# A change to a kernel

A Trainium2 kernel in raw Bass. Each change is traced through the code before it is run; then its result is given, and at the end why.

## The inputs

The reference program's inputs, by name, type and shape:

~~~text
x: float32 [64, 256, 256]
ctx_768: float32 [64, 120, 192]
L0_xattn_Wq: float32 [256, 256]
L0_xattn_Wk: float32 [192, 256]
L0_xattn_Wv: float32 [192, 256]
L0_xattn_Wo: float32 [256, 256]
L0_xattn_bo: float32 [256]
L0_ffn_ln1_g: float32 [256]
L0_ffn_ln1_b: float32 [256]
L0_ffn_w1: float32 [1024, 256]
L0_ffn_b1: float32 [1024]
L0_ffn_ln2_g: float32 [1024]
L0_ffn_ln2_b: float32 [1024]
L0_ffn_w2: float32 [256, 1024]
L0_ffn_b2: float32 [256]
~~~

## The kernel

This version passes the check below. Parts that the changes do not touch are left out, as marked.

~~~python
from contextlib import ExitStack
import numpy as np
import concourse.bass as bass
from concourse import mybir
P = 128
ALU = mybir.AluOpType
ACT = mybir.ActivationFunctionType
AX = mybir.AxisListType
F32 = mybir.dt.float32
F16 = mybir.dt.float16
BF16 = mybir.dt.bfloat16
HEADS = 8
LN_EPS = 1e-5
QMAX = 127.0
CLIP = 1e-5
MAGIC = 12582912.0
def live(b, n):
    return not isinstance(b, int) or 0 <= b < n
def after(eng, sem, count):
    if not (isinstance(count, int) and count <= 0):
        eng.wait_ge(sem, count)
def steps(eng, first, last, skew_first, skew_last, body):
    for i in range(first, skew_first):
        body(i, i % 2)
    with eng.Fori(skew_first, skew_last - 1, 2) as i:
        for p in range(2):
            body(i + p, p)
    for i in range(skew_last, last):
        body(i, i % 2)
def xattn_ffn(nc, x, ctx_kv, wq, wk, wv, wo, bo, ln1_g, ln1_b, w1, b1, ln2_g, ln2_b, w2, b2, out):
    NB, ROWS, D = x.shape
    _, KV, DC = ctx_kv.shape
    F = w1.shape[0]
    T = ROWS // P
    C = D // P
    CP = DC // 2
    FC = F // P
    HD = D // HEADS
    HC = HEADS // C
    SCALE = float(HD) ** -0.5
    TERMS = 3 * HD
    STACK = TERMS + 2
    NBIAS = 6
    with ExitStack() as ctx:
        def sb(name, shape, dt=F32, scope=ctx):
            return scope.enter_context(nc.sbuf_tensor(name, shape, dt))
        def sem(name):
            return ctx.enter_context(nc.semaphore(name))
        bank = [ctx.enter_context(nc.psum_tensor(f"bank{n}", [P, 512], F32)) for n in range(4)]
        pair_a = ctx.enter_context(nc.psum_tensor("pair_a", [P, 2, 512], F32))
        pair_b = ctx.enter_context(nc.psum_tensor("pair_b", [P, 2, 512], F32))
        ident = sb("ident", [P, P])
        ident_h = sb("ident_h", [P, P], F16)
        ident_b = sb("ident_b", [P, P], BF16)
# ... lines 55 to 61 left out
        bo_bc = sb("bo_bc", [P, D])
        neg_half = sb("neg_half", [P, 2 * T])
        neg_one = sb("neg_one", [P, 2 * T])
        w1_t = sb("w1_t", [P, C, F], BF16)
        w2_t = sb("w2_t", [P, FC, D], BF16)
        w_mean = sb("w_mean", [P, 2])
        dq_w = sb("dq_w", [P, 2])
        inv_dq1 = sb("inv_dq1", [P, 1])
        bias_mov = sb("bias_mov", [T * NBIAS, T, F], BF16)
# ... lines 71 to 73 left out
        g2_bc = sb("g2_bc", [P, F])
        b2n_bc = sb("b2n_bc", [P, F])
        q_max = sb("q_max", [P, T])
        eps_t = sb("eps_t", [P, T])
        hq = sb("hq", [P, NB, T, D], BF16)
        h_dq = sb("h_dq", [P, NB, T])
        bias_row = sb("bias_row", [P, NB, T, NBIAS], BF16)
        prep_mem = ctx.enter_context(ExitStack())
# ... lines 82 to 87 left out
        b1_row = sb("b1_row", [1, F], scope=prep_mem)
        b1_res = sb("b1_res", [1, F], scope=prep_mem)
        b1_part = sb("b1_part", [1, 3, F], BF16, scope=prep_mem)
# ... lines 91 to 93 left out
        rows_load = sem("rows_load")
# ... lines 95 to 100 left out
        s_b1 = sem("s_b1")
# ... lines 102 to 104 left out
        pool_chain = sem("pool_chain")
# ... lines 106 to 147 left out
        xr_loaded = [sem(f"xr_loaded{p}") for p in range(2)]
        x1_stored = [sem(f"x1_stored{p}") for p in range(2)]
        xr_done = sem("xr_done")
# ... lines 151 to 153 left out
        res_loaded = [sem(f"res_loaded{p}") for p in range(2)]
# ... lines 155 to 166 left out
        N_CONST = 5 + C
        with nc.Block() as block:
            @block.sync
            def _(sp):
                for dst, src in (
                    (wq_sb[:, :, :], wq.rearrange("(c p) n -> p c n", p=P)),
                    (wk_sb[:, :, :], wk.rearrange("(c p) n -> p c n", p=CP)),
                    (wv_sb[:, :, :], wv.rearrange("(c p) n -> p c n", p=CP)),
                    (wo_sb[:, :, :], wo.rearrange("(c p) n -> p c n", p=P)),
                    (bo_bc[:, :], bo.rearrange("(a n) -> a n", a=1).to_broadcast([P, D])),
                ):
                    sp.dma_start(dst, src).then_inc(s_load, 16)
                for dst, src in (
                    (w1_raw[:, :, :], w1.rearrange("(c p) n -> p c n", p=P)),
                    (w2_raw[:, :, :], w2.rearrange("(c p) n -> p c n", p=P)),
                    (b1_row[:, :], b1.rearrange("(a n) -> a n", a=1)),
                ):
                    sp.dma_start(dst, src).then_inc(w_load, 16)
                for dst, src in ((g1_bc, ln1_g), (b1n_bc, ln1_b), (g2_bc, ln2_g), (b2n_bc, ln2_b), (b2_bc, b2)):
                    n = src.shape[0]
                    sp.dma_start(dst[:, :], src.rearrange("(a n) -> a n", a=1).to_broadcast([P, n])).then_inc(rows_load, 16)
                sp.wait_ge(s_load, 16 * 5)
            @block.gpsimd
            def _(pool):
                n = 0
                for m in (ident, ident_h, ident_b):
                    pool.memset(m[:, :], 0.0).then_inc(s_id, 1)
                    n += 1
                    pool.wait_ge(s_id, n)
                    pool.affine_select(out=m[:, :], in_=m[:, :], compare_op=ALU.not_equal, fill=1.0,
                                       base=0, pattern=[[-1, P]], channel_multiplier=1).then_inc(s_id, 1)
                    n += 1
                pool.memset(eps_t[:, :], LN_EPS).then_inc(s_const, 1)
                pool.memset(q_max[:, :], QMAX).then_inc(s_const, 1)
                pool.memset(neg_half[:, :], -0.5).then_inc(s_const, 1)
                pool.memset(neg_one[:, :], -1.0).then_inc(s_const, 1)
                pool.memset(spread[:, :, :], 0.0).then_inc(s_id, 1)
                n += 1
                for c in range(C):
                    for j in range(HC):
                        pool.wait_ge(s_id, n)
                        v = spread[:, c, 32 * j:32 * j + 32]
                        pool.affine_select(out=v, in_=v, compare_op=ALU.not_equal, fill=1.0,
                                           base=-(32 * j + 16 * c), pattern=[[0, 32]],
                                           channel_multiplier=1).then_inc(s_id, 1)
                        n += 1
                pool.wait_ge(s_id, n)
            @block.vector
            def _(dve):
                dve.memset(ones[:, :], 1.0).then_inc(s_const, 1)
                dve.memset(sum_sel[:, :, :], 0.0).then_inc(s_sel, 1)
                dve.wait_ge(s_sel, 1)
                for c in range(C):
                    dve.memset(sum_sel[:, c, 16 * c:16 * c + 16], 1.0).then_inc(s_const, 1)
        with nc.Block() as block:
            @block.sync
            def _(sp):
                sp.wait_ge(s_b1, 5)
                for t in range(T):
                    for n, part in enumerate((0, 1, 2, 0, 1, 0)):
                        r = t * NBIAS + n
                        sp.dma_start(bias_mov[r:r + 1, t, :], b1_part[0:1, part, :]).then_inc(rows_load, 16)
                sp.wait_ge(rows_load, 16 * (5 + T * NBIAS))
            @block.vector
            def _(dve):
                dve.memset(bias_mov[:, :, :], 0.0).then_inc(s_b1, 1)
                dve.wait_ge(w_load, 16 * 3)
                dve.tensor_copy(b1_part[:, 0, :], b1_row[:, :]).then_inc(s_b1, 1)
                dve.wait_ge(s_b1, 2)
                dve.tensor_tensor(b1_res[:, :], b1_row[:, :], b1_part[:, 0, :], ALU.subtract).then_inc(s_b1, 1)
                dve.wait_ge(s_b1, 3)
                dve.tensor_copy(b1_part[:, 1, :], b1_res[:, :]).then_inc(s_b1, 1)
                dve.wait_ge(s_b1, 4)
                dve.tensor_tensor(b1_part[:, 2, :], b1_res[:, :], b1_part[:, 1, :], ALU.subtract).then_inc(s_b1, 1)
                for m, w in enumerate((w1_raw, w2_raw)):
                    dve.tensor_reduce(w_abs[:, m:m + 1], w[:, :, :], AX.XY, ALU.add,
                                      apply_absolute_value=True).then_inc(s_prep, 1)
                dve.wait_ge(s_wtr, 1)
                dve.tensor_scalar(w_mean[:, :], bank[0][:, 0:2], 1.0 / (F * D), CLIP, ALU.mult, ALU.max).then_inc(s_prep, 1)
                dve.wait_ge(s_prep, 3)
                dve.reciprocal(w_inv[:, :], w_mean[:, :]).then_inc(s_prep, 1)
                dve.tensor_scalar(dq_w[:, :], w_mean[:, :], 1.0 / QMAX, None, ALU.mult).then_inc(s_prep, 1)
                dve.wait_ge(s_prep, 5)
                dve.tensor_scalar(inv_dq1[:, :], w_inv[:, 0:1], QMAX, None, ALU.mult).then_inc(s_prep, 1)
                for m, (w, wt) in enumerate(((w1_raw, w1_q), (w2_raw, w2_q))):
                    dve.tensor_scalar(w[:, :, :], w[:, :, :], w_inv[:, m:m + 1], MAGIC, ALU.mult, ALU.add).then_inc(s_prep, 1)
                    dve.wait_ge(s_prep, 7 + 3 * m)
                    dve.tensor_scalar(w[:, :, :], w[:, :, :], MAGIC, 1.0, ALU.subtract, ALU.min).then_inc(s_prep, 1)
                    dve.wait_ge(s_prep, 8 + 3 * m)
                    dve.tensor_scalar(wt[:, :, :], w[:, :, :], -1.0, None, ALU.max).then_inc(s_prep, 1)
                n = 0
                for c in range(C):
                    n += 1
                    dve.wait_ge(s_wtr, n + 1)
                    dve.tensor_copy(w1_t[:, c, :], bank[n % 2][:, :].bitcast(BF16)).then_inc(s_wcp, 1)
                for g in range(2):
                    n += 1
                    dve.wait_ge(s_wtr, n + 1)
                    dve.tensor_copy(w2_t[:, 4 * g:4 * g + 4, :].rearrange("p f n -> p (f n)"),
                                    bank[n % 2][:, :].bitcast(BF16)).then_inc(s_wcp, 1)
            @block.tensor
            def _(pe):
                pe.wait_ge(s_prep, 2)
                pe.matmul(bank[0][:, 0:2], ones[:, :], w_abs[:, :], start=True, stop=True).then_inc(s_wtr, 1)
                pe.wait_ge(s_prep, 12)
                n = 0
                for c in range(C):
                    n += 1
                    if n > 2:
                        pe.wait_ge(s_wcp, n - 2)
                    for f in range(FC):
                        mm = pe.transpose(bank[n % 2][:, 64 * f:64 * f + 64].bitcast(BF16),
                                          w1_q[:, f, c * P:(c + 1) * P], ident_b[:, :])
                    mm.then_inc(s_wtr, 1)
                for g in range(2):
                    n += 1
                    pe.wait_ge(s_wcp, n - 2)
                    for f in range(4):
                        for c in range(C):
                            o = 64 * (2 * f + c)
                            mm = pe.transpose(bank[n % 2][:, o:o + 64].bitcast(BF16),
                                              w2_q[:, c, (4 * g + f) * P:(4 * g + f + 1) * P], ident_b[:, :])
                    mm.then_inc(s_wtr, 1)
# ... lines 290 to 311 left out
        xr = sb("xr", [P, 2, T, D], scope=attn_mem)
# ... lines 313 to 331 left out
        A0, A1, L0, L1 = -5, NB + 3, 4, NB - 6
        def left(b):
            return min(b, NB) if isinstance(b, int) else b
        with nc.Block() as block:
            @block.sync
            def _(sp):
                def restack(b, p):
                    if isinstance(b, int) and b == 0:
                        sp.wait_ge(klo_done, 1)
                    else:
                        sp.wait_ge(max_done, (b - 1) * T + 1)
                    for n, (q, k) in enumerate(((0, 2), (1, 2), (0, 3))):
                        for j in range(HC):
                            sp.dma_start(stack[HD * n:HD * n + HD, p, :, j, :, :],
                                         parts[HD * j:HD * j + HD, p, q:k + 1:k - q, :, :]).then_inc(stacked[p], 16)
                def step(i, p):
                    if live(i + 2, NB):
                        restack(i + 2, p)
                    b = i - 2
                    if live(b, NB):
                        sp.wait_ge(xb_done, b + 1)
                        sp.dma_start(out[b].rearrange("(t p) n -> p t n", p=P), xb[:, p, :, :]).then_inc(x1_stored[p], 16)
                    if live(i, NB):
                        after(sp, h_centred, i - 1)
                        sp.dma_start(xr[:, p, :, :], x[i].rearrange("(t p) n -> p t n", p=P)).then_inc(xr_loaded[p], 16)
                sp.wait_ge(stack_ready, 4)
                steps(sp, A0, A1, L0, L1, step)
                for p in range(2):
                    sp.wait_ge(x1_stored[p], NB * 8)
            @block.gpsimd
            def _(pool):
                def load(b, p):
                    after(pool, xn_done, b - 1)
                    pool.dma_start(x_in[:, p, :, :], x[b].rearrange("(t p) n -> p t n", p=P)).then_inc(x_loaded[p], 16)
                def load_context(b, p):
                    after(pool, ctxt_ps, b - 1)
                    pool.dma_start(ctx_in[:, p, :], ctx_kv[b]).then_inc(ctx_loaded[p], 16)
                def prepare(b, p):
                    after(pool, xt_ps, b - 1)
                    pool.wait_ge(stats_done, b + 1)
                    pool.tensor_tensor(x_r[:, p, :], x_ve[:, p, :], neg_half[:, 0:T], ALU.pow).then_inc(pool_chain, 1)
                    pool.wait_ge(pool_chain, b * 3 + 1)
                    pool.tensor_tensor(x_mr[:, p, :], x_mv[:, p, :, 0], x_r[:, p, :], ALU.mult).then_inc(pool_chain, 1)
                    pool.wait_ge(pool_chain, b * 3 + 2)
                    pool.tensor_tensor(x_nmr[:, p, :], x_mr[:, p, :], neg_one[:, 0:T], ALU.mult).then_inc(pool_chain, 1)
                    pool.wait_ge(pool_chain, b * 3 + 3)
                    for t in range(T):
                        last = pool.tensor_scalar(xn[:, p, t, :], x_in[:, p, t, :], x_r[:, p, t:t + 1],
                                                  x_nmr[:, p, t:t + 1], ALU.mult, ALU.add)
                    last.then_inc(xn_done, 1)
                def step(i, p):
# ... lines 383 to 390 left out
                    b = i - 1
                    if live(b, NB):
                        pool.wait_ge(xr_loaded[q], (b - q) * 8 + 16)
                        for t in range(T):
                            last = pool.tensor_tensor(xr[:, q, t, :], xr[:, q, t, :], bo_bc[:, :], ALU.add)
                        last.then_inc(xr_done, 1)
                    if live(i + 5, NB):
                        load(i + 5, 1 - p)
                    if live(i + 4, NB):
                        prepare(i + 4, p)
# ... lines 401 to 731 left out
        bias_st = sb("bias_st", [T * NBIAS, 2, P], BF16)
        h_t = sb("h_t", [P, 2, C, ROWS], BF16)
        g = sb("g", [P, 2, T, F])
        g_sum = sb("g_sum", [P, 2, T])
        g_nm = sb("g_nm", [P, 2, T])
        g_dev = sb("g_dev", [P, F], BF16)
        g_ssq = sb("g_ssq", [P, 2, T])
        g_ve = sb("g_ve", [P, 2, T])
        g_r = sb("g_r", [P, 2, T])
        g_max = sb("g_max", [P, 2, T])
        g_clip = sb("g_clip", [P, 2, T])
        g_inv = sb("g_inv", [P, 2, T])
        g_qs = sb("g_qs", [P, 2, T])
        g_dq = sb("g_dq", [P, 2, T])
        g_t = sb("g_t", [P, T, FC, P], BF16)
        res = sb("res", [P, 2, T, D])
        ht_ps = sem("ht_ps")
        ht_done = sem("ht_done")
        biast_ps = sem("biast_ps")
        biast_done = sem("biast_done")
        u_ps = sem("u_ps")
        gelu_done = sem("gelu_done")
        gnm_done = sem("gnm_done")
        ssq_done = sem("ssq_done")
        gve_done = sem("gve_done")
        gr_done = sem("gr_done")
        g_chain = [sem(f"g_chain{t}") for t in range(T)]
        gqs_done = sem("gqs_done")
        g_scales = sem("g_scales")
        gdq_done = sem("gdq_done")
        gq_done = sem("gq_done")
        gt_ps = sem("gt_ps")
        gt_done = sem("gt_done")
        y2_ps = sem("y2_ps")
        out_done = sem("out_done")
        stored = [sem(f"stored{p}") for p in range(2)]
        ht_p = bank[0][:, 0:256].bitcast(BF16).rearrange("p (c n) -> p c n", c=C)
        biast_p = bank[1][0:T * NBIAS, 0:P]
        y2_p = [bank[2 + t][:, 0:D] for t in range(T)]
        u_p = pair_a
        gt_p = pair_b[:, :, :].rearrange("p g (f n) -> p (g f) n", n=P)
        A0, A1, L0, L1 = -2, NB + 1, 2, NB - 2
        with nc.Block() as block:
            @block.sync
            def _(sp):
                def step(i, p):
                    q = 1 - p
                    b = i - 1
                    if live(b, NB):
                        sp.wait_ge(out_done, b * T + T)
                        sp.dma_start(out[b].rearrange("(t p) n -> p t n", p=P), res[:, q, :, :]).then_inc(stored[q], 16)
                    if live(i, NB):
                        after(sp, stored[p], (i - p) * 8)
                        sp.dma_start(res[:, p, :, :], out[i].rearrange("(t p) n -> p t n", p=P)).then_inc(res_loaded[p], 16)
                steps(sp, A0, A1, L0, L1, step)
                for p in range(2):
                    sp.wait_ge(stored[p], NB * 8)
            @block.gpsimd
            def _(pool):
                def step(i, p):
                    q = 1 - p
                    def quantise(t):
                        pool.wait_ge(g_scales, i * T + t + 1)
                        pool.tensor_tensor(g_qs[:, p, t:t + 1], g_inv[:, p, t:t + 1], q_max[:, 0:1], ALU.mult).then_inc(gqs_done, 1)
                        pool.wait_ge(gqs_done, i * T + t + 1)
                        pool.tensor_tensor(g_dq[:, p, t:t + 1], g_clip[:, p, t:t + 1], dq_w[:, 1:2], ALU.mult).then_inc(gdq_done, 1)
                        pool.tensor_scalar(g[:, p, t, :], g[:, p, t, :], g_qs[:, p, t:t + 1], MAGIC,
                                           ALU.mult, ALU.add).then_inc(gq_done, 1)
                    if live(i, NB):
                        quantise(0)
                    b = i + 1
                    if live(b, NB):
                        pool.wait_ge(gve_done, b + 1)
                        pool.tensor_tensor(g_r[:, q, :], g_ve[:, q, :], neg_half[:, 0:T], ALU.pow).then_inc(gr_done, 1)
                    if live(i, NB):
                        quantise(1)
                steps(pool, A0, A1, L0, L1, step)
            @block.vector
            def _(dve):
                def step(i, p):
                    q = 1 - p
                    def centre(t):
                        dve.wait_ge(gr_done, i + 1)
                        dve.scalar_tensor_tensor(out=g[:, p, t, :], in0=g[:, p, t, :], scalar=g_nm[:, p, t:t + 1],
                                                 in1=g2_bc[:, :], op0=ALU.add, op1=ALU.mult).then_inc(g_chain[t], 1)
                    def scale(t):
                        dve.wait_ge(g_chain[t], i * 4 + 1)
                        dve.scalar_tensor_tensor(out=g[:, p, t, :], in0=g[:, p, t, :], scalar=g_r[:, p, t:t + 1],
                                                 in1=b2n_bc[:, :], op0=ALU.mult, op1=ALU.add).then_inc(g_chain[t], 1)
                    def magnitude(t):
                        dve.wait_ge(g_chain[t], i * 4 + 2)
                        dve.tensor_reduce(g_max[:, p, t:t + 1], g[:, p, t, :], AX.X, ALU.max,
                                          apply_absolute_value=True).then_inc(g_chain[t], 1)
                    def clip(t):
                        dve.wait_ge(g_chain[t], i * 4 + 3)
                        dve.tensor_scalar(g_clip[:, p, t:t + 1], g_max[:, p, t:t + 1], CLIP, None, ALU.max).then_inc(g_chain[t], 1)
                    def invert(t):
                        dve.wait_ge(g_chain[t], i * 4 + 4)
                        dve.reciprocal(g_inv[:, p, t:t + 1], g_clip[:, p, t:t + 1]).then_inc(g_scales, 1)
                    if live(i, NB):
                        centre(0)
                        scale(0)
                        magnitude(0)
                        centre(1)
                        clip(0)
                        invert(0)
                        scale(1)
                        magnitude(1)
                        clip(1)
                        invert(1)
                    b = i - 1
                    if live(b, NB):
                        dve.wait_ge(res_loaded[q], (b - q) * 8 + 16)
                        dve.wait_ge(gdq_done, b * T + T)
                        for t in range(T):
                            dve.wait_ge(y2_ps, b * T + t + 1)
                            dve.scalar_tensor_tensor(out=res[:, q, t, :], in0=y2_p[t], scalar=g_dq[:, q, t:t + 1],
                                                     in1=res[:, q, t, :], op0=ALU.mult, op1=ALU.add).then_inc(out_done, 1)
                steps(dve, A0, A1, L0, L1, step)
            @block.scalar
            def _(act):
                def step(i, p):
                    q = 1 - p
                    def gelu(b, q, t):
                        after(act, gt_ps, (b - 2) * T + t + 1)
                        act.wait_ge(u_ps, b * T + t + 1)
                        act.activation(g[:, q, t, :], u_p[:, :, :].rearrange("p a n -> p (a n)"), ACT.Gelu,
                                       scale=h_dq[:, b, t:t + 1], accum_out=g_sum[:, q, t:t + 1]).then_inc(gelu_done, 1)
                        act.wait_ge(gelu_done, b * T + t + 1)
                        act.activation(g_nm[:, q, t:t + 1], g_sum[:, q, t:t + 1], ACT.Copy, scale=-1.0 / F).then_inc(gnm_done, 1)
                    def squares(b, q, t):
                        act.wait_ge(gnm_done, b * T + t + 1)
                        if t:
                            act.wait_ge(ssq_done, b * T + t)
                        act.activation(g_dev[:, :], g[:, q, t, :], ACT.Square, bias=g_nm[:, q, t:t + 1],
                                       accum_out=g_ssq[:, q, t:t + 1]).then_inc(ssq_done, 1)
                    def evacuate(b, t):
                        act.wait_ge(gt_ps, b * T + t + 1)
                        after(act, y2_ps, (b - 1) * T + t + 1)
                        act.activation(g_t[:, t, :, :], gt_p, ACT.Copy, bias=-MAGIC).then_inc(gt_done, 1)
                    if live(i + 1, NB):
                        gelu(i + 1, q, 0)
                    if live(i - 1, NB):
                        evacuate(i - 1, 1)
                    b = i + 1
                    if live(b, NB):
                        squares(b, q, 0)
                        gelu(b, q, 1)
                        squares(b, q, 1)
                        act.wait_ge(ssq_done, b * T + T)
                        act.activation(g_ve[:, q, :], g_ssq[:, q, :], ACT.Identity, bias=eps_t[:, 0:1],
                                       scale=1.0 / F).then_inc(gve_done, 1)
                    if live(i, NB):
                        evacuate(i, 0)
                    b = i + 2
                    if live(b, NB):
                        act.wait_ge(ht_ps, b + 1)
                        act.activation(h_t[:, p, :, :], ht_p, ACT.Copy).then_inc(ht_done, 1)
                        act.wait_ge(biast_ps, b + 1)
                        act.activation(bias_st[:, p, :], biast_p, ACT.Copy).then_inc(biast_done, 1)
                steps(act, A0, A1, L0, L1, step)
            @block.tensor
            def _(pe):
                def step(i, p):
                    q = 1 - p
                    def first(b, q, t):
                        if t == 0:
                            pe.wait_ge(ht_done, b + 1)
                            pe.wait_ge(biast_done, b + 1)
                        after(pe, gelu_done, b * T + t)
                        for n in range(F // 512):
                            cols = slice(n * 512, (n + 1) * 512)
                            for c in range(C):
                                pe.matmul(u_p[:, n, :], h_t[:, q, c, t * P:(t + 1) * P], w1_t[:, c, cols],
                                          start=(c == 0), stop=False)
                            last = pe.matmul(u_p[:, n, :], bias_st[:, q, :], bias_mov[:, t, cols],
                                             start=False, stop=True)
                        last.then_inc(u_ps, 1)
                    def turn(b, p, t):
                        pe.wait_ge(gq_done, b * T + t + 1)
                        after(pe, gt_done, b * T + t)
                        for f in range(FC):
                            last = pe.transpose(gt_p[:, f, :], g[:, p, t, f * P:(f + 1) * P], ident[:, :])
                        last.then_inc(gt_ps, 1)
                    def second(b, t):
                        pe.wait_ge(gt_done, b * T + t + 1)
                        after(pe, out_done, (b - 1) * T + t + 1)
                        for f in range(FC):
                            last = pe.matmul(y2_p[t], g_t[:, t, f, :], w2_t[:, f, :],
                                             start=(f == 0), stop=(f == FC - 1))
                        last.then_inc(y2_ps, 1)
                    if live(i + 1, NB):
                        first(i + 1, q, 0)
                    if live(i - 1, NB):
                        turn(i - 1, q, 1)
                    if live(i + 1, NB):
                        first(i + 1, q, 1)
                    if live(i - 1, NB):
                        second(i - 1, 1)
                    if live(i, NB):
                        turn(i, p, 0)
                        second(i, 0)
                    b = i + 2
                    if live(b, NB):
                        after(pe, ht_done, b)
                        for c in range(C):
                            for t in range(T):
                                last = pe.transpose(ht_p[:, c, t * P:(t + 1) * P],
                                                    hq[:, b, t, c * P:(c + 1) * P], ident_b[:, :])
                        last.then_inc(ht_ps, 1)
                        after(pe, biast_done, b)
                        pe.matmul(biast_p, bias_row[:, b, :, :].rearrange("p t n -> p (t n)"), ident_b[:, :],
                                  start=True, stop=True).then_inc(biast_ps, 1)
                steps(pe, A0, A1, L0, L1, step)
INS = ["x", "ctx_768", "L0_xattn_Wq", "L0_xattn_Wk", "L0_xattn_Wv", "L0_xattn_Wo", "L0_xattn_bo",
       "L0_ffn_ln1_g", "L0_ffn_ln1_b", "L0_ffn_w1", "L0_ffn_b1", "L0_ffn_ln2_g", "L0_ffn_ln2_b",
       "L0_ffn_w2", "L0_ffn_b2"]
def kernel(**inputs):
# ... lines 950 to 953 left out
    for name in INS:
        a = np.ascontiguousarray(inputs[name])
        arrays[f"in_{name}"] = a
        args.append(nc.dram_tensor(f"in_{name}", a.shape, mybir.dt.from_np(a.dtype), kind="ExternalInput").ap())
    out = nc.dram_tensor("out", inputs["x"].shape, F32, kind="ExternalOutput").ap()
# ... lines 959 to 962 left out
~~~

## The check

Each version is built for the chip and then run in the instruction-level simulator with its race detector on. The run must end, and the outputs must be finite and agree with the reference within bounds. A version can fail by a data race, a semaphore race, a deadlock, NaN or inf, wrong values, a read of memory that it has not written, or a refusal by the build. The simulator fills memory that was never written with NaN and refuses most reads of bytes that still belong to an earlier tile.

## Change 1, to the kernel above

~~~diff
--- before.py
+++ after.py
@@ -46,9 +46,10 @@
             return scope.enter_context(nc.sbuf_tensor(name, shape, dt))
         def sem(name):
             return ctx.enter_context(nc.semaphore(name))
-        bank = [ctx.enter_context(nc.psum_tensor(f"bank{n}", [P, 512], F32)) for n in range(4)]
-        pair_a = ctx.enter_context(nc.psum_tensor("pair_a", [P, 2, 512], F32))
-        pair_b = ctx.enter_context(nc.psum_tensor("pair_b", [P, 2, 512], F32))
+        banks = ctx.enter_context(nc.psum_tensor("banks", [P, 8, 512], F32))
+        bank = [banks[:, n, :] for n in range(4)]
+        pair_a = banks[:, 4:6, :]
+        pair_b = banks[:, 6:8, :]
         ident = sb("ident", [P, P])
         ident_h = sb("ident_h", [P, P], F16)
         ident_b = sb("ident_b", [P, P], BF16)
@@ -67,7 +68,7 @@
         w_mean = sb("w_mean", [P, 2])
         dq_w = sb("dq_w", [P, 2])
         inv_dq1 = sb("inv_dq1", [P, 1])
-        bias_mov = sb("bias_mov", [T * NBIAS, T, F], BF16)
+        bias_mov = sb("bias_mov", [NBIAS, F], BF16)
         g1_bc = sb("g1_bc", [P, D])
         b1n_bc = sb("b1n_bc", [P, D])
         b2_bc = sb("b2_bc", [P, D])
@@ -78,6 +79,9 @@
         hq = sb("hq", [P, NB, T, D], BF16)
         h_dq = sb("h_dq", [P, NB, T])
         bias_row = sb("bias_row", [P, NB, T, NBIAS], BF16)
+        hq_rows = hq[:, :, :, :].rearrange("p b t n -> p (b t) n")
+        h_dq_rows = h_dq[:, :, :].rearrange("p b (t o) -> p (b t) o", o=1)
+        bias_rows = bias_row[:, :, :, :].rearrange("p b t n -> p (b t) n")
         prep_mem = ctx.enter_context(ExitStack())
         w1_raw = sb("w1_raw", [P, FC, D], scope=prep_mem)
         w2_raw = sb("w2_raw", [P, C, F], scope=prep_mem)
@@ -221,22 +225,19 @@
         with nc.Block() as block:
             @block.sync
             def _(sp):
-                sp.wait_ge(s_b1, 5)
-                for t in range(T):
-                    for n, part in enumerate((0, 1, 2, 0, 1, 0)):
-                        r = t * NBIAS + n
-                        sp.dma_start(bias_mov[r:r + 1, t, :], b1_part[0:1, part, :]).then_inc(rows_load, 16)
-                sp.wait_ge(rows_load, 16 * (5 + T * NBIAS))
+                sp.wait_ge(s_b1, 4)
+                for n, part in enumerate((0, 1, 2, 0, 1, 0)):
+                    sp.dma_start(bias_mov[n:n + 1, :], b1_part[0:1, part, :]).then_inc(rows_load, 16)
+                sp.wait_ge(rows_load, 16 * (5 + NBIAS))
             @block.vector
             def _(dve):
-                dve.memset(bias_mov[:, :, :], 0.0).then_inc(s_b1, 1)
                 dve.wait_ge(w_load, 16 * 3)
                 dve.tensor_copy(b1_part[:, 0, :], b1_row[:, :]).then_inc(s_b1, 1)
+                dve.wait_ge(s_b1, 1)
+                dve.tensor_tensor(b1_res[:, :], b1_row[:, :], b1_part[:, 0, :], ALU.subtract).then_inc(s_b1, 1)
                 dve.wait_ge(s_b1, 2)
-                dve.tensor_tensor(b1_res[:, :], b1_row[:, :], b1_part[:, 0, :], ALU.subtract).then_inc(s_b1, 1)
+                dve.tensor_copy(b1_part[:, 1, :], b1_res[:, :]).then_inc(s_b1, 1)
                 dve.wait_ge(s_b1, 3)
-                dve.tensor_copy(b1_part[:, 1, :], b1_res[:, :]).then_inc(s_b1, 1)
-                dve.wait_ge(s_b1, 4)
                 dve.tensor_tensor(b1_part[:, 2, :], b1_res[:, :], b1_part[:, 1, :], ALU.subtract).then_inc(s_b1, 1)
                 for m, w in enumerate((w1_raw, w2_raw)):
                     dve.tensor_reduce(w_abs[:, m:m + 1], w[:, :, :], AX.XY, ALU.add,
@@ -366,7 +367,7 @@
                 def load_context(b, p):
                     after(pool, ctxt_ps, b - 1)
                     pool.dma_start(ctx_in[:, p, :], ctx_kv[b]).then_inc(ctx_loaded[p], 16)
-                def prepare(b, p):
+                def prepare(b, p, between):
                     after(pool, xt_ps, b - 1)
                     pool.wait_ge(stats_done, b + 1)
                     pool.tensor_tensor(x_r[:, p, :], x_ve[:, p, :], neg_half[:, 0:T], ALU.pow).then_inc(pool_chain, 1)
@@ -374,7 +375,7 @@
                     pool.tensor_tensor(x_mr[:, p, :], x_mv[:, p, :, 0], x_r[:, p, :], ALU.mult).then_inc(pool_chain, 1)
                     pool.wait_ge(pool_chain, b * 3 + 2)
                     pool.tensor_tensor(x_nmr[:, p, :], x_mr[:, p, :], neg_one[:, 0:T], ALU.mult).then_inc(pool_chain, 1)
-                    pool.wait_ge(pool_chain, b * 3 + 3)
+                    between()
                     for t in range(T):
                         last = pool.tensor_scalar(xn[:, p, t, :], x_in[:, p, t, :], x_r[:, p, t:t + 1],
                                                   x_nmr[:, p, t:t + 1], ALU.mult, ALU.add)
@@ -388,16 +389,21 @@
                         for t in range(T):
                             last = pool.tensor_tensor(xb[:, p, t, :], xr[:, p, t, :], b2_bc[:, :], ALU.add)
                         last.then_inc(xb_done, 1)
-                    b = i - 1
-                    if live(b, NB):
-                        pool.wait_ge(xr_loaded[q], (b - q) * 8 + 16)
-                        for t in range(T):
-                            last = pool.tensor_tensor(xr[:, q, t, :], xr[:, q, t, :], bo_bc[:, :], ALU.add)
-                        last.then_inc(xr_done, 1)
                     if live(i + 5, NB):
                         load(i + 5, 1 - p)
+                    def add_bo():
+                        b = i - 1
+                        if live(i + 4, NB):
+                            pool.wait_ge(pool_chain, (i + 4) * 3 + 3)
+                        if live(b, NB):
+                            pool.wait_ge(xr_loaded[q], (b - q) * 8 + 16)
+                            for t in range(T):
+                                last = pool.tensor_tensor(xr[:, q, t, :], xr[:, q, t, :], bo_bc[:, :], ALU.add)
+                            last.then_inc(xr_done, 1)
                     if live(i + 4, NB):
-                        prepare(i + 4, p)
+                        prepare(i + 4, p, add_bo)
+                    else:
+                        add_bo()
                     b = i - 2
                     if live(b, NB):
                         after(pool, bias_kept, b - 1)
@@ -729,219 +735,174 @@
                         last.then_inc(spread_ps, 1)
                 steps(pe, A0, A1, L0, L1, step)
         attn_mem.close()
-        bias_st = sb("bias_st", [T * NBIAS, 2, P], BF16)
-        h_t = sb("h_t", [P, 2, C, ROWS], BF16)
-        g = sb("g", [P, 2, T, F])
-        g_sum = sb("g_sum", [P, 2, T])
-        g_nm = sb("g_nm", [P, 2, T])
-        g_dev = sb("g_dev", [P, F], BF16)
-        g_ssq = sb("g_ssq", [P, 2, T])
-        g_ve = sb("g_ve", [P, 2, T])
-        g_r = sb("g_r", [P, 2, T])
-        g_max = sb("g_max", [P, 2, T])
-        g_clip = sb("g_clip", [P, 2, T])
-        g_inv = sb("g_inv", [P, 2, T])
-        g_qs = sb("g_qs", [P, 2, T])
-        g_dq = sb("g_dq", [P, 2, T])
-        g_t = sb("g_t", [P, T, FC, P], BF16)
-        res = sb("res", [P, 2, T, D])
+        NT = NB * T
+        bias_st = sb("bias_st", [NBIAS, 2, P], BF16)
+        h_t = sb("h_t", [P, 2, C, P], BF16)
+        g = sb("g", [P, 2, F])
+        g_sum = sb("g_sum", [P, 2])
+        g_nm = sb("g_nm", [P, 2])
+        g_dev = sb("g_dev", [P, 2, F], BF16)
+        g_ssq = sb("g_ssq", [P, 2])
+        g_ve = sb("g_ve", [P, 2])
+        g_r = sb("g_r", [P, 2])
+        gn = sb("gn", [P, 2, F])
+        g_max = sb("g_max", [P, 2])
+        g_clip = sb("g_clip", [P, 2])
+        g_inv = sb("g_inv", [P, 2])
+        g_qs = sb("g_qs", [P, 2])
+        g_dq = sb("g_dq", [P, 2])
+        g_t = sb("g_t", [P, 2, FC, P], BF16)
+        res = sb("res", [P, 2, D])
         ht_ps = sem("ht_ps")
         ht_done = sem("ht_done")
-        biast_ps = sem("biast_ps")
-        biast_done = sem("biast_done")
         u_ps = sem("u_ps")
         gelu_done = sem("gelu_done")
         gnm_done = sem("gnm_done")
         ssq_done = sem("ssq_done")
         gve_done = sem("gve_done")
         gr_done = sem("gr_done")
-        g_chain = [sem(f"g_chain{t}") for t in range(T)]
-        gqs_done = sem("gqs_done")
+        g_centred = sem("g_centred")
+        g_chain = sem("g_chain")
         g_scales = sem("g_scales")
         gdq_done = sem("gdq_done")
+        gqs_done = sem("gqs_done")
         gq_done = sem("gq_done")
         gt_ps = sem("gt_ps")
         gt_done = sem("gt_done")
         y2_ps = sem("y2_ps")
         out_done = sem("out_done")
         stored = [sem(f"stored{p}") for p in range(2)]
-        ht_p = bank[0][:, 0:256].bitcast(BF16).rearrange("p (c n) -> p c n", c=C)
-        biast_p = bank[1][0:T * NBIAS, 0:P]
-        y2_p = [bank[2 + t][:, 0:D] for t in range(T)]
-        u_p = pair_a
-        gt_p = pair_b[:, :, :].rearrange("p g (f n) -> p (g f) n", n=P)
-        A0, A1, L0, L1 = -2, NB + 1, 2, NB - 2
+        gt_p = banks[:, 0:2, :].rearrange("p g (f n) -> p (g f) n", n=P)
+        y2_p = bank[2][:, 0:D]
+        ht_p = bank[3][:, 0:C * P // 2].bitcast(BF16).rearrange("p (c n) -> p c n", c=C)
+        biast_p = bank[3][0:NBIAS, 512 - P:512]
+        u_p = [pair_a.rearrange("p a n -> p (a n)"), pair_b.rearrange("p a n -> p (a n)")]
+        out_rows = out.rearrange("b (t p) n -> (b t) p n", p=P)
+        A0, A1, L0, L1 = -4, NT + 2, 4, NT - 4
         with nc.Block() as block:
             @block.sync
             def _(sp):
-                def step(i, p):
-                    q = 1 - p
-                    b = i - 1
-                    if live(b, NB):
-                        sp.wait_ge(out_done, b * T + T)
-                        sp.dma_start(out[b].rearrange("(t p) n -> p t n", p=P), res[:, q, :, :]).then_inc(stored[q], 16)
-                    if live(i, NB):
-                        after(sp, stored[p], (i - p) * 8)
-                        sp.dma_start(res[:, p, :, :], out[i].rearrange("(t p) n -> p t n", p=P)).then_inc(res_loaded[p], 16)
+                def step(j, p):
+                    if live(j - 2, NT):
+                        sp.wait_ge(out_done, j - 1)
+                        sp.dma_start(out_rows[j - 2], res[:, p, :]).then_inc(stored[p], 16)
+                    if live(j, NT):
+                        after(sp, stored[p], (j - p) * 8)
+                        sp.dma_start(res[:, p, :], out_rows[j]).then_inc(res_loaded[p], 16)
                 steps(sp, A0, A1, L0, L1, step)
                 for p in range(2):
-                    sp.wait_ge(stored[p], NB * 8)
+                    sp.wait_ge(stored[p], NT * 8)
             @block.gpsimd
             def _(pool):
-                def step(i, p):
-                    q = 1 - p
-                    def quantise(t):
-                        pool.wait_ge(g_scales, i * T + t + 1)
-                        pool.tensor_tensor(g_qs[:, p, t:t + 1], g_inv[:, p, t:t + 1], q_max[:, 0:1], ALU.mult).then_inc(gqs_done, 1)
-                        pool.wait_ge(gqs_done, i * T + t + 1)
-                        pool.tensor_tensor(g_dq[:, p, t:t + 1], g_clip[:, p, t:t + 1], dq_w[:, 1:2], ALU.mult).then_inc(gdq_done, 1)
-                        pool.tensor_scalar(g[:, p, t, :], g[:, p, t, :], g_qs[:, p, t:t + 1], MAGIC,
+                def step(j, p):
+                    if live(j + 2, NT):
+                        after(pool, g_chain, j * 3 + 1)
+                        pool.wait_ge(gve_done, j + 3)
+                        pool.tensor_tensor(g_r[:, p:p + 1], g_ve[:, p:p + 1], neg_half[:, 0:1], ALU.pow).then_inc(gr_done, 1)
+                    if live(j, NT):
+                        pool.wait_ge(g_scales, j + 1)
+                        pool.tensor_tensor(g_qs[:, p:p + 1], g_inv[:, p:p + 1], q_max[:, 0:1], ALU.mult).then_inc(gqs_done, 1)
+                        pool.wait_ge(gqs_done, j + 1)
+                        pool.tensor_tensor(g_dq[:, p:p + 1], g_clip[:, p:p + 1], dq_w[:, 1:2], ALU.mult).then_inc(gdq_done, 1)
+                        pool.tensor_scalar(gn[:, p, :], gn[:, p, :], g_qs[:, p:p + 1], MAGIC,
                                            ALU.mult, ALU.add).then_inc(gq_done, 1)
-                    if live(i, NB):
-                        quantise(0)
-                    b = i + 1
-                    if live(b, NB):
-                        pool.wait_ge(gve_done, b + 1)
-                        pool.tensor_tensor(g_r[:, q, :], g_ve[:, q, :], neg_half[:, 0:T], ALU.pow).then_inc(gr_done, 1)
-                    if live(i, NB):
-                        quantise(1)
                 steps(pool, A0, A1, L0, L1, step)
             @block.vector
             def _(dve):
-                def step(i, p):
+                def step(j, p):
                     q = 1 - p
-                    def centre(t):
-                        dve.wait_ge(gr_done, i + 1)
-                        dve.scalar_tensor_tensor(out=g[:, p, t, :], in0=g[:, p, t, :], scalar=g_nm[:, p, t:t + 1],
-                                                 in1=g2_bc[:, :], op0=ALU.add, op1=ALU.mult).then_inc(g_chain[t], 1)
-                    def scale(t):
-                        dve.wait_ge(g_chain[t], i * 4 + 1)
-                        dve.scalar_tensor_tensor(out=g[:, p, t, :], in0=g[:, p, t, :], scalar=g_r[:, p, t:t + 1],
-                                                 in1=b2n_bc[:, :], op0=ALU.mult, op1=ALU.add).then_inc(g_chain[t], 1)
-                    def magnitude(t):
-                        dve.wait_ge(g_chain[t], i * 4 + 2)
-                        dve.tensor_reduce(g_max[:, p, t:t + 1], g[:, p, t, :], AX.X, ALU.max,
-                                          apply_absolute_value=True).then_inc(g_chain[t], 1)
-                    def clip(t):
-                        dve.wait_ge(g_chain[t], i * 4 + 3)
-                        dve.tensor_scalar(g_clip[:, p, t:t + 1], g_max[:, p, t:t + 1], CLIP, None, ALU.max).then_inc(g_chain[t], 1)
-                    def invert(t):
-                        dve.wait_ge(g_chain[t], i * 4 + 4)
-                        dve.reciprocal(g_inv[:, p, t:t + 1], g_clip[:, p, t:t + 1]).then_inc(g_scales, 1)
-                    if live(i, NB):
-                        centre(0)
-                        scale(0)
-                        magnitude(0)
-                        centre(1)
-                        clip(0)
-                        invert(0)
-                        scale(1)
-                        magnitude(1)
-                        clip(1)
-                        invert(1)
-                    b = i - 1
-                    if live(b, NB):
-                        dve.wait_ge(res_loaded[q], (b - q) * 8 + 16)
-                        dve.wait_ge(gdq_done, b * T + T)
-                        for t in range(T):
-                            dve.wait_ge(y2_ps, b * T + t + 1)
-                            dve.scalar_tensor_tensor(out=res[:, q, t, :], in0=y2_p[t], scalar=g_dq[:, q, t:t + 1],
-                                                     in1=res[:, q, t, :], op0=ALU.mult, op1=ALU.add).then_inc(out_done, 1)
+                    if live(j, NT):
+                        dve.wait_ge(g_centred, j + 1)
+                        dve.wait_ge(gr_done, j + 1)
+                        dve.scalar_tensor_tensor(out=gn[:, p, :], in0=gn[:, p, :], scalar=g_r[:, p:p + 1],
+                                                 in1=b2n_bc[:, :], op0=ALU.mult, op1=ALU.add).then_inc(g_chain, 1)
+                    if live(j - 2, NT):
+                        dve.wait_ge(res_loaded[p], (j - p) * 8)
+                        dve.wait_ge(gdq_done, j - 1)
+                        dve.wait_ge(y2_ps, j - 1)
+                        dve.scalar_tensor_tensor(out=res[:, p, :], in0=y2_p, scalar=g_dq[:, p:p + 1],
+                                                 in1=res[:, p, :], op0=ALU.mult, op1=ALU.add).then_inc(out_done, 1)
+                    if live(j, NT):
+                        dve.wait_ge(g_chain, j * 3 + 1)
+                        dve.tensor_reduce(g_max[:, p:p + 1], gn[:, p, :], AX.X, ALU.max,
+                                          apply_absolute_value=True).then_inc(g_chain, 1)
+                    if live(j + 1, NT):
+                        after(dve, gt_ps, j)
+                        dve.wait_ge(gnm_done, j + 2)
+                        dve.scalar_tensor_tensor(out=gn[:, q, :], in0=g[:, q, :], scalar=g_nm[:, q:q + 1],
+                                                 in1=g2_bc[:, :], op0=ALU.add, op1=ALU.mult).then_inc(g_centred, 1)
+                    if live(j, NT):
+                        dve.wait_ge(g_chain, j * 3 + 2)
+                        dve.tensor_scalar(g_clip[:, p:p + 1], g_max[:, p:p + 1], CLIP, None, ALU.max).then_inc(g_chain, 1)
+                        dve.wait_ge(g_chain, j * 3 + 3)
+                        dve.reciprocal(g_inv[:, p:p + 1], g_clip[:, p:p + 1]).then_inc(g_scales, 1)
                 steps(dve, A0, A1, L0, L1, step)
             @block.scalar
             def _(act):
-                def step(i, p):
+                def step(j, p):
                     q = 1 - p
-                    def gelu(b, q, t):
-                        after(act, gt_ps, (b - 2) * T + t + 1)
-                        act.wait_ge(u_ps, b * T + t + 1)
-                        act.activation(g[:, q, t, :], u_p[:, :, :].rearrange("p a n -> p (a n)"), ACT.Gelu,
-                                       scale=h_dq[:, b, t:t + 1], accum_out=g_sum[:, q, t:t + 1]).then_inc(gelu_done, 1)
-                        act.wait_ge(gelu_done, b * T + t + 1)
-                        act.activation(g_nm[:, q, t:t + 1], g_sum[:, q, t:t + 1], ACT.Copy, scale=-1.0 / F).then_inc(gnm_done, 1)
-                    def squares(b, q, t):
-                        act.wait_ge(gnm_done, b * T + t + 1)
-                        if t:
-                            act.wait_ge(ssq_done, b * T + t)
-                        act.activation(g_dev[:, :], g[:, q, t, :], ACT.Square, bias=g_nm[:, q, t:t + 1],
-                                       accum_out=g_ssq[:, q, t:t + 1]).then_inc(ssq_done, 1)
-                    def evacuate(b, t):
-                        act.wait_ge(gt_ps, b * T + t + 1)
-                        after(act, y2_ps, (b - 1) * T + t + 1)
-                        act.activation(g_t[:, t, :, :], gt_p, ACT.Copy, bias=-MAGIC).then_inc(gt_done, 1)
-                    if live(i + 1, NB):
-                        gelu(i + 1, q, 0)
-                    if live(i - 1, NB):
-                        evacuate(i - 1, 1)
-                    b = i + 1
-                    if live(b, NB):
-                        squares(b, q, 0)
-                        gelu(b, q, 1)
-                        squares(b, q, 1)
-                        act.wait_ge(ssq_done, b * T + T)
-                        act.activation(g_ve[:, q, :], g_ssq[:, q, :], ACT.Identity, bias=eps_t[:, 0:1],
+                    b = j + 2
+                    if live(b, NT):
+                        after(act, g_centred, b - 1)
+                        act.wait_ge(u_ps, b + 1)
+                        act.activation(g[:, p, :], u_p[p], ACT.Gelu, scale=h_dq_rows[:, b, :],
+                                       accum_out=g_sum[:, p:p + 1]).then_inc(gelu_done, 1)
+                        act.wait_ge(gelu_done, b + 1)
+                        act.activation(g_nm[:, p:p + 1], g_sum[:, p:p + 1], ACT.Copy, scale=-1.0 / F).then_inc(gnm_done, 1)
+                        act.wait_ge(gnm_done, b + 1)
+                        act.activation(g_dev[:, p, :], g[:, p, :], ACT.Square, bias=g_nm[:, p:p + 1],
+                                       accum_out=g_ssq[:, p:p + 1]).then_inc(ssq_done, 1)
+                        after(act, gr_done, b - 1)
+                        act.wait_ge(ssq_done, b + 1)
+                        act.activation(g_ve[:, p:p + 1], g_ssq[:, p:p + 1], ACT.Identity, bias=eps_t[:, 0:1],
                                        scale=1.0 / F).then_inc(gve_done, 1)
-                    if live(i, NB):
-                        evacuate(i, 0)
-                    b = i + 2
-                    if live(b, NB):
+                    b = j - 1
+                    if live(b, NT):
+                        act.wait_ge(gt_ps, b + 1)
+                        after(act, y2_ps, b - 1)
+                        act.activation(g_t[:, q, :, :], gt_p, ACT.Copy, bias=-MAGIC).then_inc(gt_done, 1)
+                    b = j + 4
+                    if live(b, NT):
                         act.wait_ge(ht_ps, b + 1)
-                        act.activation(h_t[:, p, :, :], ht_p, ACT.Copy).then_inc(ht_done, 1)
-                        act.wait_ge(biast_ps, b + 1)
-                        act.activation(bias_st[:, p, :], biast_p, ACT.Copy).then_inc(biast_done, 1)
+                        after(act, u_ps, b - 1)
+                        act.activation(h_t[:, p, :, :], ht_p, ACT.Copy)
+                        act.activation(bias_st[:, p, :], biast_p, ACT.Copy).then_inc(ht_done, 1)
                 steps(act, A0, A1, L0, L1, step)
             @block.tensor
             def _(pe):
-                def step(i, p):
+                def step(j, p):
                     q = 1 - p
-                    def first(b, q, t):
-                        if t == 0:
-                            pe.wait_ge(ht_done, b + 1)
-                            pe.wait_ge(biast_done, b + 1)
-                        after(pe, gelu_done, b * T + t)
+                    b = j + 3
+                    if live(b, NT):
+                        pe.wait_ge(ht_done, b + 1)
+                        after(pe, gelu_done, b - 1)
                         for n in range(F // 512):
                             cols = slice(n * 512, (n + 1) * 512)
                             for c in range(C):
-                                pe.matmul(u_p[:, n, :], h_t[:, q, c, t * P:(t + 1) * P], w1_t[:, c, cols],
+                                pe.matmul(u_p[q][:, cols], h_t[:, q, c, :], w1_t[:, c, cols],
                                           start=(c == 0), stop=False)
-                            last = pe.matmul(u_p[:, n, :], bias_st[:, q, :], bias_mov[:, t, cols],
+                            last = pe.matmul(u_p[q][:, cols], bias_st[:, q, :], bias_mov[:, cols],
                                              start=False, stop=True)
                         last.then_inc(u_ps, 1)
-                    def turn(b, p, t):
-                        pe.wait_ge(gq_done, b * T + t + 1)
-                        after(pe, gt_done, b * T + t)
+                    b = j + 4
+                    if live(b, NT):
+                        after(pe, ht_done, b)
+                        for c in range(C):
+                            pe.transpose(ht_p[:, c, :], hq_rows[:, b, c * P:(c + 1) * P], ident_b[:, :])
+                        pe.matmul(biast_p, bias_rows[:, b, :], ident_b[:, :], start=True, stop=True).then_inc(ht_ps, 1)
+                    b = j - 1
+                    if live(b, NT):
+                        pe.wait_ge(gq_done, b + 1)
+                        after(pe, gt_done, b)
                         for f in range(FC):
-                            last = pe.transpose(gt_p[:, f, :], g[:, p, t, f * P:(f + 1) * P], ident[:, :])
+                            last = pe.transpose(gt_p[:, f, :], gn[:, q, f * P:(f + 1) * P], ident[:, :])
                         last.then_inc(gt_ps, 1)
-                    def second(b, t):
-                        pe.wait_ge(gt_done, b * T + t + 1)
-                        after(pe, out_done, (b - 1) * T + t + 1)
+                        pe.wait_ge(gt_done, b + 1)
+                        after(pe, out_done, b)
                         for f in range(FC):
-                            last = pe.matmul(y2_p[t], g_t[:, t, f, :], w2_t[:, f, :],
+                            last = pe.matmul(y2_p, g_t[:, q, f, :], w2_t[:, f, :],
                                              start=(f == 0), stop=(f == FC - 1))
                         last.then_inc(y2_ps, 1)
-                    if live(i + 1, NB):
-                        first(i + 1, q, 0)
-                    if live(i - 1, NB):
-                        turn(i - 1, q, 1)
-                    if live(i + 1, NB):
-                        first(i + 1, q, 1)
-                    if live(i - 1, NB):
-                        second(i - 1, 1)
-                    if live(i, NB):
-                        turn(i, p, 0)
-                        second(i, 0)
-                    b = i + 2
-                    if live(b, NB):
-                        after(pe, ht_done, b)
-                        for c in range(C):
-                            for t in range(T):
-                                last = pe.transpose(ht_p[:, c, t * P:(t + 1) * P],
-                                                    hq[:, b, t, c * P:(c + 1) * P], ident_b[:, :])
-                        last.then_inc(ht_ps, 1)
-                        after(pe, biast_done, b)
-                        pe.matmul(biast_p, bias_row[:, b, :, :].rearrange("p t n -> p (t n)"), ident_b[:, :],
-                                  start=True, stop=True).then_inc(biast_ps, 1)
                 steps(pe, A0, A1, L0, L1, step)
 INS = ["x", "ctx_768", "L0_xattn_Wq", "L0_xattn_Wk", "L0_xattn_Wv", "L0_xattn_Wo", "L0_xattn_bo",
        "L0_ffn_ln1_g", "L0_ffn_ln1_b", "L0_ffn_w1", "L0_ffn_b1", "L0_ffn_ln2_g", "L0_ffn_ln2_b",
~~~

### Trace

1. The hunks, in order.
 - PSUM: four `bank` tensors and two pairs become views of one `banks` tensor [P, 8, 512]. `bank[n]`, `pair_a` and `pair_b` are now access patterns.
 - `bias_mov` shrinks from [12, T, F] to [6, F].
 - `hq_rows`, `h_dq_rows` and `bias_rows` are new views.
 - Second block: the memset goes, and `s_b1` counts and the `rows_load` total change.
 - Attention, Pool: the `xr` add moves behind `load(i + 5)` and into `prepare`, and the last `pool_chain` wait moves into `add_bo`.
 - FFN: rewritten per row tile. NT = NB*T, with new slots, `gn`, `g_centred`, a single `g_chain`, bank map and skews.

2. PSUM views. `banks` takes 8 x 2 KiB = 16 KiB per partition, as the four banks and two pairs did. `bank[n]` covers bank n, `pair_a` banks 4-5, `pair_b` banks 6-7. `bank[n % 2][:, 64 * f:64 * f + 64].bitcast(BF16)` starts on a 4-byte address and keeps unit step. Nothing is added to the total.

3. `bias_mov` without its memset: is every row written? `for n, part in enumerate((0, 1, 2, 0, 1, 0))` writes rows 0 to 5, the full tile. `s_b1` goes part 0 = 1, residual = 2, part 1 = 3, part 2 = 4. The waits 1, 2, 3 sit before each dependent read, and SP waits 4. `rows_load` reaches 16*(5+6) = 176, which is the number awaited. The zero blocks served only to separate the two t halves of the 12 rows; now `bias_st` has six rows of one tile, so the contraction over 6 gives the same sum.

4. Attention Pool. Is `x_nmr` still awaited before `tensor_scalar`? `prepare` is called only if `live(i + 4, NB)`, and under that same test `add_bo` waits `pool_chain` at (i+4)*3+3, the old value. At i = -4 the wait is 3 and the `xr` part is skipped. At i = NB-4 and later the else branch runs the `xr` add without it. At i = NB, b = NB-1 is still added. All items are covered once.

5. Can the move deadlock? `xr_done` for i-1 now follows the waits on `xt_ps` (i+3) and `stats_done` (i+5). `load(i + 5)` needs `xn_done` i+4, given by Pool's own step i-1, so it cannot block. Whether Vector awaits `xr_done` of i-1 before it issues the stats of i+4 lies in a left-out step. The printed lines show no such cycle, and this stays the open item.

6. FFN trip ranges. Plain steps run -4 to 3, the loop covers 4 to NT-5 (`Fori(4, NT - 5, 2)`, starts up to NT-6), then NT-4 to NT+1. In the loop j+4 is at most NT-1 and j-2 at least 2. Item 0: PE transposes it at j=-4 and ACT copies it to slot 0. PE runs first at j=-3 (q=0), GELU at j=-2 (p=0), centring at j=-1 (q=0), scaling at j=0. The slots agree. Item NT-1 gets its transpose and second matmul at j=NT, and its output and store at j=NT+1.

7. Deadlock in the FFN, at middle step j=10.
 - PE: needs `ht_done` 14 and `gelu_done` 12 (ACT step 9), `gq_done` 10 (Pool step 9), `gt_done` 9 (ACT step 9), then `gt_done` 10 (ACT step 10), `out_done` 9 (Vector step 10).
 - ACT: needs `g_centred` 11 (Vector step 9), `u_ps` 13 (PE step 9), `gr_done` 11 (Pool step 8), `gt_ps` 10 (PE's turn, step 10), then `ht_ps` 15 (PE, earlier in step 10).
 - Vector: needs `g_centred` 11 (its own step 9), `gr_done` 11 (Pool step 8), `y2_ps` 9 (PE step 9), `gdq_done` 9 (Pool step 8), `gt_ps` 10, and `gnm_done` 12 (ACT step 9).
 - Pool: needs `g_chain` 31 (Vector's first instruction of step 10), `gve_done` 13 (ACT step 10), and `g_scales` 11 (Vector's end).
 PE's turn precedes everything that awaits it inside the step, and Vector's output for item 8 precedes its wait on `gt_ps` 10. No cycle closes.

8. Reuse of `g`, `g_nm`, `g_dev`, `g_sum`. GELU of b overwrites item b-2. `after(act, g_centred, b - 1)` covers Vector's read, and ACT has already waited `ssq_done` b-1 for the squares. Does anything cover `g_ssq`, read by the `g_ve` activation of b-2? PE's first matmul of b follows `ht_done` b+1, whose increment ACT issues after that activation, and `u_ps` b+1 returns to ACT. The Trainium skill's PSUM page makes the ScalarE queue strict FIFO. The chain closes it.

9. Reuse of `gn`. Centring of j+1 overwrites item j-1; its last reader is PE's transpose, covered by `after(dve, gt_ps, j)`. Scaling waits `g_centred` j+1, the maximum waits 3j+1, Pool's in-place multiply waits `g_scales`, and PE waits `gq_done`. The three `g_chain` increments per item give 3j+1, 3j+2, 3j+3, all from Vector.

10. Small columns.
 - `g_r`: Pool rewrites j+2 after `g_chain` 3j+1, the scaling of j.
 - `g_ve`: ACT waits `gr_done` b-1.
 - `g_clip`: Vector already waited `gdq_done` j-1.
 - `g_inv`: `gt_ps` j implies Pool's `gq_done` j, after its read of j-2.
 - `g_qs`: `g_scales` j+1 follows `gt_ps` j, hence the multiply of j-2.
 - `g_dq`: Pool's write for j follows `g_scales` j+1, issued after Vector's output of j-2.

11. `h_t` has no increment of its own. `act.activation(h_t[:, p, :, :], ht_p, ACT.Copy)` is followed by the `bias_st` copy with `ht_done`. May PE read `h_t` early? Both are ACT instructions in a strict FIFO, and the increment is on the later one; the skill's wording about engine queues supports this for ACT, though it gives no explicit completion statement. The WAR side is closed by `after(act, u_ps, b - 1)`.

12. Bank sharing. Bank 3 holds `ht_p` at fp32 columns 0-127 and `biast_p` at 384-511. The `start=True` matmul clears bits, not data, so the transposed values remain. PE writes b only after `ht_done` b, and ACT reads only after `ht_ps` b+1, attached to PE's last write, so no engine pair meets there. `gt_p` in banks 0-1 is guarded by `gt_done`, `y2_p` in bank 2 by `out_done`. `u_p[q]` for b waits `gelu_done` b-1 while ACT reads the other pair. Each 512-column chunk begins with its own `start`.

13. `res` and DMA. At j=10, p=0: the output of item 8 needs five loads, 80 = (10-0)*8. SP waits `out_done` 9, stores, waits `stored[0]` 80 (five stores), then loads. So one load and one store at most are in flight per slot semaphore. The final wait NT*8 equals NT/2 stores of 16. `out_rows` merges (b t) with an even row stride, and its x1 rows were awaited at the attention block's end.

14. Values and space. `h_dq_rows[:, b, :]` is [P, 1]; `g_ve` uses scale 1/F and eps; centre-times-gain, then rstd plus bias, rounding, and `bias=-MAGIC` are unchanged. `g` plus `gn` equal the old `g`; `g_dev` grows 2 KiB, while `res`, `h_t` and `bias_mov` shrink, so space is not a concern.

15. Weighing. No printed line yields a fault. The riskiest new access is the in-place life of `gn`, closed by `after(dve, gt_ps, j)`. The residual doubts are the later `xr_done` against left-out Vector order, which would be a deadlock, and the unsignalled `h_t` write. The forecast is a pass.

Verdict before the run: it passes the check (chance of passing: 82 in 100).

### Result

The version passed the check.

## Why change 1 passed

A near version failed with a data race:

~~~text
RaceCondition: Single-core race (core 0)
WRITE(g_ve) without proper synchronization with prior op READ(g_ve) which is Pool instruction #1690, but this WRITE is only synchronized with Pool instructions through #1689.
Prior Instruction I-3654 :  PL TensorTensor wait:S[gve_done]>=1 out=[dt.float32@g_r_set:[[2, 128], [1, 1]]] in=[dt.float32@g_ve_set:[[2, 128], [1, 1]], dt.float32@neg_half_set:[[4, 128], [1, 1]]] op=AluOpType.pow  update:S[gr_done]++1
[cut]
~~~

From that version to this one:

~~~diff
--- before.py
+++ after.py
@@ -797,4 +797,5 @@
                 def step(j, p):
                     if live(j + 2, NT):
+                        after(pool, g_chain, j * 3 + 1)
                         pool.wait_ge(gve_done, j + 3)
                         pool.tensor_tensor(g_r[:, p:p + 1], g_ve[:, p:p + 1], neg_half[:, 0:1], ALU.pow).then_inc(gr_done, 1)
@@ -852,4 +853,5 @@
                         act.activation(g_dev[:, p, :], g[:, p, :], ACT.Square, bias=g_nm[:, p:p + 1],
                                        accum_out=g_ssq[:, p:p + 1]).then_inc(ssq_done, 1)
+                        after(act, gr_done, b - 1)
                         act.wait_ge(ssq_done, b + 1)
                         act.activation(g_ve[:, p:p + 1], g_ssq[:, p:p + 1], ACT.Identity, bias=eps_t[:, 0:1],
~~~

The easiest break was the two-slot columns `g_ve` and `g_r`. ACT writes `g_ve` for item b into the slot of item b-2, which Pool reads for its power. For b = 2 and 3 its other waits, `after(act, g_centred, b - 1)` and `u_ps`, do not imply that read: centring of b-2 then waits only `gnm_done`, since `after(dve, gt_ps, j)` is skipped at a count of 0 or less, and it comes before `gr_done` is needed. In the old kernel centring itself waited `gr_done`.

The line that holds it is `after(act, gr_done, b - 1)`. For b = 2 it waits 1, the increment on Pool's read for item 0. The near version lacked it, and the message names that read: the Pool TensorTensor waiting `gve_done` >= 1 and updating `gr_done`, with the `g_ve` write synchronized only through #1689, one short of #1690. Item 2 as the writer is likely; the message does not print it.

The other added line, `after(pool, g_chain, j * 3 + 1)`, guards `g_r`: Pool's write for j+2 must follow Vector's scaling of j, and `g_centred` comes before that scaling. At j = 0 it waits 1. Its absence alone was not run. The rule, that a reused slot's writer must wait for its last reader on another engine, comes from the message and the code.

The trace in hindsight. The forecast was right. Step 10 decided it: it names `gr_done` b-1 for `g_ve` and `g_chain` 3j+1 for `g_r`, the two guards the near version lacked. Step 15 put the greatest risk on `gn`, a place that step 9 closes, whereas the near failure lay in `g_ve`. Step 5 rested on a left-out Vector order; the run ended, so the simulator met no deadlock there. Step 11's copy to `h_t` without its own increment was accepted by the simulator's race detector, which does not settle the chip; it rests on ScalarE's strict FIFO and the increment on the later copy.

To carry over. When a pipeline is re-cut so that a stage no longer waits for a producer it used to wait for, list every small two-slot column and find, for its rewrite at b, the wait that implies the cross-engine read at b-2.
